# A change to a kernel

A Trainium2 kernel in raw Bass. Each change is traced through the code before it is run; then its result is given, and at the end why.

## The inputs

From the reference program:

~~~python
kernel_name = 'mk_decoder_postln_d1_seqx_r4_3b5641'
~~~

The reference program's inputs, by name, type and shape:

~~~text
x: float32 [8, 512, 256]
ctx_1024: float32 [8, 512, 256]
L0_attn_w_qkv: float32 [768, 256]
L0_attn_w_proj: float32 [256, 256]
L0_attn_b_proj: float32 [256]
L0_attn_rel_bias_table: float32 [32, 16]
L0_ffn_centroids: float32 [8, 256]
L0_ffn_ln_g: float32 [8, 256]
L0_ffn_ln_b: float32 [8, 256]
L0_ffn_w1: float32 [8, 1024, 256]
L0_ffn_b1: float32 [8, 1024]
L0_ffn_w2: float32 [8, 256, 1024]
L0_ffn_b2: float32 [8, 256]
~~~

## The kernel

This version passes the check below. Parts that the changes do not touch are left out, as marked.

~~~python
import concourse.bass as bass
import numpy as np
from concourse import mybir
from concourse.alu_op_type import AluOpType as ALU
from contextlib import ExitStack
ACT = mybir.ActivationFunctionType
AX = mybir.AxisListType
F32 = mybir.dt.float32
F32R = mybir.dt.float32r
I32 = mybir.dt.int32
BF16 = mybir.dt.bfloat16
U32 = mybir.dt.uint32
B, N, C = 8, 512, 256
H, D = 16, 16
P = 128
NC = N // P
DC = C // P
G = H // 4
EPS = 1e-5
E, F = 8, 1024
T_ALL = B * N
# ... lines 22 to 52 left out
def wait(eng, s, value, passed=None):
    if isinstance(value, int):
        if value > 0:
            eng.wait_ge(s, value)
        return
    eng.wait_ge(s, value)
    if passed is not None:
        eng.sem_inc(passed, 1)
def self_attention(nc, io, scratch, kst, qst, vals, passed):
    sp_passed, pe_passed, dve_passed, pool_passed = passed
    ctx = ExitStack()
    sb = lambda name, shape, dt=F32: ctx.enter_context(nc.sbuf_tensor(name, shape, dt))
    sem = lambda name: ctx.enter_context(nc.semaphore(name))
    with ctx:
# ... lines 67 to 81 left out
        w_out = sb("w_out", [P, G, C])
# ... lines 83 to 94 left out
        onrm = sb("onrm", [P, G, N])
        xr = sb("xr", [P, NC, C])
        x1 = sb("x1", [P, NC, C])
# ... lines 98 to 104 left out
        ms = [ctx.enter_context(nc.psum_tensor(f"ms{i}", [P, N], F32)) for i in range(2)]
        with ExitStack() as c0:
# ... lines 107 to 116 left out
            with tmp:
# ... lines 118 to 124 left out
                far_mask = onrm[0:2, :, :]
                norm_sel_f32 = probs[:, 1, 3, :].rearrange("p (i m) -> p i m", i=4)
                reverse = x1[:, 0, 0:P]
                flip_banks = (ot[0], ot[1], ms[0], ms[1])
# ... lines 129 to 135 left out
                def _(sp):
# ... lines 137 to 147 left out
                    sp.dma_start(w_out[:], io["w_projT"].rearrange("g p n -> p g n")).then_inc(ld_w, 16)
# ... lines 149 to 154 left out
                    sp.dma_start(scratch["rel"][0], rel_row).then_inc(st_rel, 16)
                    sp.dma_start(scratch["rel"][1], rel_back).then_inc(st_rel, 16)
                    sp.wait_ge(st_rel, 32)
                    rel = scratch["rel"]
                    sp.dma_start(strip[:], bass.AP(rel.tensor, 0, [[1, P], [SPAN, H], [1, BAND]])).then_inc(ld_strip, 16)
                    sp.wait_ge(far_hi, 1)
                    sp.wait_ge(far_lo, 1)
                    far = scratch["far"]
# ... lines 163 to 165 left out
                    sp.dma_start(strip_rows[:], bass.AP(rel.tensor, H * SPAN, [[1, P], [SPAN, H], [1, BAND]])).then_inc(ld_strip_rows, 16)
                    sp.wait_ge(cleared, 2)
                    sp.dma_start(qst[CONST_ROW:SHIFT_ROW].bitcast(F32), far.rearrange("c s h n -> (c s) h n")).then_inc(ld_far, 16)
                    sp.dma_start(scratch["zero"], qst[ROWS - 2:ROWS, 0:4, :].bitcast(F32)).then_inc(ld_far, 16)
# ... lines 170 to 173 left out
                def _(pe):
                    pe.wait_ge(ld_tab, 96)
                    nc.tensor.matmul(ms[0][0:H, 0:SPAN], table, onehot, start=True, stop=True)
                    nc.tensor.matmul(ms[1][0:H, 0:SPAN], table, onehot_back, start=True, stop=True).then_inc(rel_mm, 1)
# ... lines 178 to 200 left out
                def _(dve):
                    dve.wait_ge(rel_mm, 1)
                    nc.vector.tensor_scalar(rel_row, ms[0][0:H, 0:SPAN], 1.0 / SELF_SCALE, None, ALU.mult)
                    nc.vector.tensor_scalar(rel_back, ms[1][0:H, 0:SPAN], 1.0 / SELF_SCALE, None, ALU.mult).then_inc(rel_sb, 1)
# ... lines 205 to 224 left out
                def _(pool):
# ... lines 226 to 228 left out
                    nc.gpsimd.partition_all_reduce(table_max, table_abs, BUCKETS, bass.bass_isa.ReduceOp.max).then_inc(table_done, 1)
                    pool.wait_ge(table_done, 1)
                    nc.gpsimd.tensor_scalar(table_big[:], table_max, SAFE_BIAS, 1e30, ALU.is_gt, ALU.mult)
        qk_mm, qk_hi, qk_lo, v_mm, v_nat, v_ready = (sem(n) for n in (
            "qk_mm", "qk_hi", "qk_lo", "v_mm", "v_nat", "v_ready"))
        st_parts = [sem("st_q"), sem("st_k")]
        ld_slot = [sem(f"ld_slot{g}") for g in range(G)]
        scored, biased, exped, summed, ot_read, on_ready = (sem(n) for n in (
            "scored", "biased", "exped", "summed", "ot_read", "on_ready"))
        turn1, norm1, norm2 = sem("turn1"), sem("norm1"), sem("norm2")
        out_mm, out_read, have_stat, have_mv, have_rstd, have_x1 = (sem(n) for n in (
            "out_mm", "out_read", "have_stat", "have_mv", "have_rstd", "have_x1"))
        xt_mm, xt_hi, xt_lo = sem("xt_mm"), sem("xt_hi"), sem("xt_lo")
        st_x1, st_xp = sem("st_x1"), [sem("st_xp0"), sem("st_xp1")]
# ... lines 243 to 255 left out
        BLOCKS = G * NC
        UNITS = 4 * BLOCKS
        qkp = scratch["qk"]
# ... lines 259 to 264 left out
        def _(sp):
            def store_parts(b, i):
                for g in (2 * (i // 2), 2 * (i // 2) + 1):
                    wait(sp, ld_slot[g], SLOT_LOADS * b, sp_passed)
                wait(sp, qk_lo, 4 * b + i + 1, sp_passed)
                sp.dma_start(qkp[i % 2, :, P * (i // 2):P * (i // 2) + P].rearrange("s p n -> p s n"),
                             parts[i % 2][:].bitcast(F32)).then_inc(st_parts[i % 2], 16)
            def load_slot(b, g):
                wait(sp, scored, UNITS * (b - 1) + 16 * (g + 1), sp_passed)
                for s in st_parts:
                    wait(sp, s, 16 * (2 * b + g // 2 + 1), sp_passed)
# ... lines 276 to 281 left out
                sp.dma_start(qst[SHIFT_ROW:SHIFT_ROW + 2, 4 * g:4 * g + 4, :].bitcast(F32), scratch["zero"]).then_inc(ld_slot[g], 16)
            def put_maxima(b):
                flag = sp.value_load(general[0:1, 0:1], min_val=0, max_val=1)
                with sp.If(flag > 0):
                    wait(sp, split_max, b + 1, sp_passed)
                    sp.dma_start(scratch["shift"][0], shift_hi).then_inc(st_shift, 16)
                    sp.dma_start(scratch["shift"][1], shift_lo).then_inc(st_shift, 16)
                    wait(sp, st_shift, 32 * (b + 1), sp_passed)
                    for g in range(G):
                        wait(sp, ld_slot[g], SLOT_LOADS * (b + 1), sp_passed)
                    sp.dma_start(qst[SHIFT_ROW:SHIFT_ROW + 2].bitcast(F32), scratch["shift"]).then_inc(ld_shift, 16)
                with sp.Else():
                    sp.sem_inc(st_shift, 32)
                    sp.sem_inc(ld_shift, 16)
            def body(b, before, behind):
                wait(sp, flagged, b + 1, sp_passed)
                put_maxima(b)
# ... lines 299 to 311 stand in the diff
                if behind:
                    wait(sp, v_mm, 2 * (b + 2), sp_passed)
                    sp.dma_start(xT[:], io["xT"][bass.ds((b + 2) % B, 1)].rearrange("o (c p) n -> p (o c) n", p=P)).then_inc(ld_xT, 16)
                    load_slot(b + 1, 2)
                    wait(sp, st_ctx, 32 * (b + 1), sp_passed)
                    sp.dma_start(ctxT[:], io["ctxT"][bass.ds(b + 1, 1)].rearrange("o (c p) n -> p (o c) n", p=P)).then_inc(ld_ctx, 16)
                if before:
                    for i in (1, 0):
                        wait(sp, xt_lo, 2 * (b - 1) + 2 - i, sp_passed)
                        sp.dma_start(scratch["x1_parts"][bass.ds(b - 1, 1), :, P * i:P * i + P].rearrange("o s p n -> p (o s) n"), xparts[i][:].bitcast(F32)).then_inc(st_xp[i], 16)
                if behind:
# ... lines 323 to 325 left out
            for g in range(G):
# ... lines 327 to 330 left out
            sp.wait_ge(have_x1, B)
            sp.dma_start(scratch["x1"][B - 1].rearrange("(c p) n -> p c n", p=P), x1[:]).then_inc(st_x1, 16)
            for i in (1, 0):
                wait(sp, xt_lo, 2 * (B - 1) + 2 - i, sp_passed)
                sp.dma_start(scratch["x1_parts"][B - 1, :, P * i:P * i + P].rearrange("s p n -> p s n"), xparts[i][:].bitcast(F32)).then_inc(st_xp[i], 16)
            sp.wait_ge(st_x1, 16 * B)
# ... lines 337 to 341 left out
        def _(pe):
# ... lines 343 to 351 left out
            def weigh(b, k):
                g, c = divmod(k, NC)
                if c == 0:
                    pe.wait_ge(v_ready, G * b + g + 1)
                    wait(pe, ot_read, G * b + g - 1)
# ... lines 357 to 360 left out
                last.then_inc(summed, 1)
            def project_qk(b, i):
                if i == 0:
                    wait(pe, ld_xT, 16 * b)
                    wait(pe, norm_read, b)
                    wait(pe, out_read, 2 * (b - 2) + 1)
                if i == 1:
                    wait(pe, out_read, 2 * (b - 2) + 2)
                wait(pe, qk_lo, 4 * b + i - 1)
                col = C * (i % 2) + P * (i // 2)
                for d in range(DC):
                    last = nc.tensor.matmul(ms[i % 2][:], w_qkv[:, d, col:col + P], xT[:, d, :],
                                            start=(d == 0), stop=(d == DC - 1))
                last.then_inc(qk_mm, 1)
            def project_v(b, i):
                wait(pe, qk_lo, 4 * b + 2 + i + 1)
                for t in range(2):
                    for d in range(DC):
                        tok = P * (2 * i + t)
# ... lines 380 to 396 stand in the diff
                    wait(pe, norm_read, b + 3 if not (isinstance(b, int) and b >= B - 2) else B)
                wait(pe, v_nat, 2 * (b + 2) + i + 1 if not (isinstance(b, int) and b >= B - 2) else 2 * B)
                for t in range(NC):
                    last = nc.tensor.transpose(ms[i][:, P * t:P * t + P], x1[:, t, P * i:P * i + P], ident[:])
                last.then_inc(xt_mm, 1)
            def square_norms(b):
                wait(pe, v_nat, 2 * b + 1)
                pe.wait_ge(squared, 4 * (b + 1))
                for i in range(4):
                    last = nc.tensor.matmul(ms[0][:], norm_sel[:, i, :], squares[:, i, :], start=(i == 0), stop=(i == 3))
                last.then_inc(norm_mm, 1)
            def find_maxima(b):
                flag = pe.value_load(general[0:1, 0:1], min_val=0, max_val=1)
                with pe.If(flag > 0):
                    for g in range(G):
# ... lines 412 to 424 left out
                    pe.wait_ge(ld_shift, 16 * (b + 1))
                with pe.Else():
                    pe.sem_inc(row_mm, ROW_UNITS)
                    pe.sem_inc(turned_max, 1)
            def body(b, before, behind):
                wait(pe, flagged, b + 1, pe_passed)
                find_maxima(b)
                for k in range(BLOCKS):
                    scores(b, k)
                    if k > 0:
# ... lines 435 to 447 stand in the diff
            for i in range(4):
                project_qk(0, i)
            for i in range(2):
                project_v(0, i)
# ... lines 452 to 459 stand in the diff
        def _(act):
            def exps(b, k):
                for j in range(4):
                    act.wait_ge(biased, UNITS * b + 4 * k + j + 1)
                    if j == 0:
                        wait(act, summed, BLOCKS * b + k - 1)
                    nc.scalar.activation(probs[:, k % 2, j, :], sc[j][:], ACT.Exp, scale=SELF_SCALE).then_inc(exped, 1)
            def high_qk(b, i):
                act.wait_ge(qk_mm, 4 * b + i + 1)
                wait(act, st_parts[i % 2], 16 * (2 * b + i // 2))
                if i == 0:
                    wait(act, norm_mm, b)
                nc.scalar.activation(squares[:, i, :], ms[i % 2][:], ACT.Square).then_inc(squared, 1)
                nc.scalar.activation(parts[i % 2][:, 0, :], ms[i % 2][:], ACT.Copy).then_inc(qk_hi, 1)
            def keep_v(b, i):
                act.wait_ge(v_mm, 2 * b + i + 1)
                wait(act, v_ready, G * b)
                nc.scalar.activation(vnat[:, 2 * i:2 * i + 2, :].rearrange("p t c -> p (t c)"), ms[i][:], ACT.Copy).then_inc(v_nat, 1)
            def high_x1(b, i):
                act.wait_ge(xt_mm, 2 * b + 2 - i)
                wait(act, st_xp[i], 16 * b)
# ... lines 481 to 493 stand in the diff
                keep_v(0, i)
            batches(act, body)
            for i in (1, 0):
# ... lines 497 to 519 stand in the diff
            def low_qk(b, i):
                dve.wait_ge(qk_hi, 4 * b + i + 1)
                nc.vector.tensor_tensor(parts[i % 2][:, 1, :], ms[i % 2][:], parts[i % 2][:, 0, :].bitcast(F32),
                                        ALU.subtract).then_inc(qk_lo, 1)
            def low_x1(b, i):
                dve.wait_ge(xt_hi, 2 * b + 2 - i)
                nc.vector.tensor_tensor(xparts[i][:, 1, :], ms[i][:], xparts[i][:, 0, :].bitcast(F32),
                                        ALU.subtract).then_inc(xt_lo, 1)
            def add_x(b, i):
                dve.wait_ge(out_mm, 2 * b + i + 1)
                dve.wait_ge(xb_ready, b + 1)
# ... lines 531 to 549 stand in the diff
                nc.vector.tensor_reduce(norm_max[:], ms[0][:], AX.X, ALU.max).then_inc(norm_read, 1)
            def find_maxima(b):
                flag = dve.value_load(general[0:1, 0:1], min_val=0, max_val=1)
                with dve.If(flag > 0):
                    wait(dve, turned_max, b)
                    for h in range(H):
                        for t in range(NC):
                            n = NC * h + t
                            lo, hi, at = band_of(t)
                            dve.wait_ge(row_mm, ROW_UNITS * b + n + 1)
# ... lines 560 to 565 left out
                    dve.wait_ge(shift_hi_ready, b + 1)
                    nc.vector.scalar_tensor_tensor(out=shift_lo.bitcast(F32R), in0=sc[0][0:H, :], scalar=-1.0, in1=shift_hi,
                                                   op0=ALU.mult, op1=ALU.subtract).then_inc(split_max, 1)
                    wait(dve, st_shift, 32 * (b + 1), dve_passed)
                with dve.Else():
                    dve.sem_inc(row_band, ROW_UNITS)
                    dve.sem_inc(row_max, ROW_UNITS)
                    dve.sem_inc(shift_hi_ready, 1)
                    dve.sem_inc(split_max, 1)
            def body(b, before, behind):
# ... lines 576 to 604 stand in the diff
        def _(pool):
            def copy_v(b, g):
                wait(pool, v_nat, 2 * (b + 1), pool_passed)
                wait(pool, summed, BLOCKS * (b - 1) + NC * (g + 1), pool_passed)
                nc.gpsimd.tensor_copy(vals[:, :, 4 * g:4 * g + 4, 0:D],
                                      vnat[:, :, 4 * D * g:4 * D * g + 4 * D].rearrange("p c (h d) -> p c h d", d=D)).then_inc(v_ready, 1)
            def x_and_bias(b):
                wait(pool, ld_xnat, 16 * b, pool_passed)
                wait(pool, out_read, 2 * b, pool_passed)
                nc.gpsimd.tensor_tensor(xb[:], xnat[:], bias_out[:].rearrange("p (o n) -> p o n", o=1).to_broadcast([P, NC, C]),
                                        ALU.add).then_inc(xb_ready, 1)
            def inverse_deviation(b):
# ... lines 617 to 619 left out
                wait(pool, have_x1, b, pool_passed)
                nc.gpsimd.tensor_tensor(rstd[:], veps[:], minus_half[:], ALU.pow).then_inc(have_rstd, 1)
# ... lines 622 to 627 left out
            def decide(b):
# ... lines 629 to 631 left out
                nc.gpsimd.partition_all_reduce(norm_all[:], norm_side[:], P, bass.bass_isa.ReduceOp.max).then_inc(norm_reduced, 1)
# ... lines 633 to 635 left out
                if not isinstance(b, int) or b > 0:
# ... lines 637 to 640 left out
            def body(b, before, behind):
                copy_v(b, G - 1)
                x_and_bias(b)
                if before:
                    inverse_deviation(b - 1)
                split_ctx(b)
                if behind:
                    for g in range(G - 1):
# ... lines 649 to 651 left out
            for g in range(G - 1):
# ... lines 653 to 655 left out
def cross_attention(nc, io, scratch, kst, qst, vals, plan, passed):
    sp_passed, pe_passed, dve_passed, pool_passed = passed
    ctx = ExitStack()
    sb = lambda name, shape, dt=F32: ctx.enter_context(nc.sbuf_tensor("x_" + name, shape, dt))
    sem = lambda name: ctx.enter_context(nc.semaphore("x_" + name))
    with ctx:
# ... lines 662 to 664 left out
        x1 = sb("x1", [P, NC, C])
# ... lines 666 to 668 left out
        onrm = sb("onrm", [P, G, N])
# ... lines 670 to 713 left out
        ms = [ctx.enter_context(nc.psum_tensor(f"x_ms{i}", [P, N], F32)) for i in range(2)]
        with ExitStack() as c0:
# ... lines 716 to 720 left out
            def _(sp):
                sp.dma_start(vnat[:], io["ctx"][0].rearrange("(c p) n -> p c n", p=P)).then_inc(ld, 16)
                sp.dma_start(x1[:], scratch["x1"][0].rearrange("(c p) n -> p c n", p=P)).then_inc(ld, 16)
# ... lines 724 to 734 left out
                sp.dma_start(scratch["tokens"].rearrange("(p n) o -> p (n o)", p=P), pad[:]).then_inc(st_pad, 16)
# ... lines 736 to 748 left out
        ld_slot = [sem(f"ld_slot{g}") for g in range(G)]
        scored, exped, summed, ot_read, on_ready = (sem(n) for n in ("scored", "exped", "summed", "ot_read", "on_ready"))
        norm1, norm2 = sem("norm1"), sem("norm2")
        out_mm, out_read, have_stat, have_mv, veps_ready, have_rstd, have_x2 = (sem(n) for n in (
            "out_mm", "out_read", "have_stat", "have_mv", "veps_ready", "have_rstd", "have_x2"))
        xt_mm, xt_read, aff_mm, aff_read, pre_mm, pre_read = (sem(n) for n in (
            "xt_mm", "xt_read", "aff_mm", "aff_read", "pre_mm", "pre_read"))
# ... lines 756 to 765 left out
        BLOCKS = G * NC
        UNITS = 4 * BLOCKS
# ... lines 768 to 777 left out
        def _(sp):
            def load_slot(b, g):
                wait(sp, scored, UNITS * (b - 1) + 16 * (g + 1), sp_passed)
                for dst, name, order in ((kst, "ctx_parts", (0, 1, 0)), (qst, "x1_parts", (0, 0, 1))):
                    for r, part in enumerate(order):
                        src = scratch[name][bass.ds(b, 1), part, 64 * g:64 * g + 64].rearrange("o (h d) n -> d (o h) n", d=D)
                        sp.dma_start(dst[D * r:D * r + D, 4 * g:4 * g + 4, :].bitcast(F32), src).then_inc(ld_slot[g], 16)
                sp.dma_start(qst[SHIFT_ROW:SHIFT_ROW + 2, 4 * g:4 * g + 4, :].bitcast(F32), scratch["zero"]).then_inc(ld_slot[g], 16)
            def put_maxima(b):
                flag = sp.value_load(general[0:1, 0:1], min_val=0, max_val=1)
                with sp.If(flag > 0):
                    wait(sp, split_max, b + 1, sp_passed)
                    sp.dma_start(scratch["shift"][0], shift_hi).then_inc(st_shift, 16)
                    sp.dma_start(scratch["shift"][1], shift_lo).then_inc(st_shift, 16)
                    wait(sp, st_shift, 32 * (b + 1), sp_passed)
                    for g in range(G):
                        wait(sp, ld_slot[g], SLOT_LOADS * (b + 1), sp_passed)
                    sp.dma_start(qst[SHIFT_ROW:SHIFT_ROW + 2].bitcast(F32), scratch["shift"]).then_inc(ld_shift, 16)
# ... lines 796 to 798 left out
            def store_x2(b):
                wait(sp, weighed, b + 1, sp_passed)
                sp.dma_start(scratch["x2"][bass.ds(b, 1)].rearrange("o (c p) n -> p (o c) n", p=P), x2[:]).then_inc(st_x2, 16)
            def body(b, before, behind):
                wait(sp, flagged, b + 1, sp_passed)
                put_maxima(b)
                if behind:
                    wait(sp, v_ready, G * (b + 1), sp_passed)
                    sp.dma_start(vnat[:], io["ctx"][bass.ds(b + 1, 1)].rearrange("o (c p) n -> p (o c) n", p=P)).then_inc(ld_v, 16)
                if before:
                    wait(sp, out_read, NC * b, sp_passed)
                    sp.dma_start(x1[:], scratch["x1"][bass.ds(b, 1)].rearrange("o (c p) n -> p (o c) n", p=P)).then_inc(ld_x1, 16)
                if behind:
                    for g in range(3):
                        load_slot(b + 1, g)
                if before:
                    store_x2(b - 1)
                if behind:
                    load_slot(b + 1, 3)
            for g in range(G):
# ... lines 819 to 824 left out
        def _(pe):
# ... lines 826 to 834 left out
            def weigh(b, k):
                g, c = divmod(k, NC)
                if c == 0:
                    pe.wait_ge(v_ready, G * b + g + 1)
                    wait(pe, ot_read, G * b + g - 1)
# ... lines 840 to 843 left out
                last.then_inc(summed, 1)
            def turn_out(b, t):
                if t == 0:
                    pe.wait_ge(on_ready, G * (b + 1))
# ... lines 848 to 851 left out
                for g in range(G):
                    last = nc.tensor.transpose(ms[t % 2][:, P * g:P * g + P], onrm[:, g, P * t:P * t + P], ident[:])
                last.then_inc(out_mm, 1)
            def turn_x2(b, i):
                pe.wait_ge(have_x2, b + 1)
                pe.wait_ge(out_read, NC * b + 3 + i)
                for t in range(NC):
                    last = nc.tensor.transpose(ms[i][:, P * t:P * t + P], x2[:, t, P * i:P * i + P], ident[:])
                last.then_inc(xt_mm, 1)
            def affinities(b):
                pe.wait_ge(xt_read, 2 * (b + 1))
                for t in range(NC):
                    for d in range(DC):
                        last = nc.tensor.matmul(ms[0][:, E * t:E * t + E], x2T[:, d, P * t:P * t + P], centroids[:, d, :],
                                                start=(d == 0), stop=(d == DC - 1))
                last.then_inc(aff_mm, 1)
            def count_experts(b):
                pe.wait_ge(chose, b + 1)
                flat = chosen[:].rearrange("p t e -> p (t e)")
                nc.tensor.matmul(ms[1][:, 0:NC * E], earlier[:], flat, start=True, stop=True)
                nc.tensor.matmul(ms[1][:, NC * E:2 * NC * E], ones[:], flat, start=True, stop=True).then_inc(pre_mm, 1)
            def find_maxima(b):
                flag = pe.value_load(general[0:1, 0:1], min_val=0, max_val=1)
                with pe.If(flag > 0):
                    for g in range(G):
# ... lines 877 to 893 left out
            def body(b, before, behind):
                wait(pe, flagged, b + 1, pe_passed)
                find_maxima(b)
                for k in range(BLOCKS):
# ... lines 898 to 900 left out
                    elif before:
                        weigh(b - 1, BLOCKS - 1)
                    if before and 2 <= k < 6:
                        turn_out(b - 1, k - 2)
                    if before and k in (9, 10):
                        turn_x2(b - 1, k - 9)
                    if before and k == 12:
                        affinities(b - 1)
                    if before and k == 14:
                        count_experts(b - 1)
            batches(pe, body)
            weigh(B - 1, BLOCKS - 1)
# ... lines 913 to 919 left out
        def _(act):
            def exps(b, k):
                for j in range(4):
                    act.wait_ge(scored, UNITS * b + 4 * k + j + 1)
                    if j == 0:
                        wait(act, summed, BLOCKS * b + k - 1)
                    nc.scalar.activation(probs[:, k % 2, j, :], sc[j][:], ACT.Exp, scale=CROSS_SCALE).then_inc(exped, 1)
            def keep_x2T(b, i):
                act.wait_ge(xt_mm, 2 * b + i + 1)
                wait(act, aff_mm, b)
                nc.scalar.activation(x2T[:, i, :], ms[i][:], ACT.Copy).then_inc(xt_read, 1)
# ... lines 931 to 934 left out
            def body(b, before, behind):
                for k in range(BLOCKS):
                    exps(b, k)
                    if before and k in (10, 11):
                        keep_x2T(b - 1, k - 10)
                    if before and k == 13:
# ... lines 941 to 946 left out
        def _(dve):
            def normalise(b, g):
                n = G * b + g
                dve.wait_ge(summed, BLOCKS * b + NC * (g + 1))
                nc.vector.transpose(turned[:].rearrange("p q f -> p (q f)"), ot[g % 2][:]).then_inc(ot_read, 1)
                dve.wait_ge(ot_read, n + 1)
                nc.vector.reciprocal(rden[:], turned[:, :, D]).then_inc(norm1, 1)
                dve.wait_ge(norm1, n + 1)
                nc.vector.tensor_tensor(normed[:], turned[:], rden[:].rearrange("p (q o) -> p q o", o=1).to_broadcast([P, 4 * NC, 32]),
                                        ALU.mult).then_inc(norm2, 1)
                dve.wait_ge(norm2, n + 1)
                if g == 0:
                    wait(dve, out_mm, NC * b)
                nc.vector.transpose(onrm[:, g, :], normed[:].rearrange("p q f -> p (q f)")).then_inc(on_ready, 1)
            def add_x(b, t):
                dve.wait_ge(out_mm, NC * b + t + 1)
                wait(dve, ld_x1, 16 * b)
                wait(dve, have_x2, b)
                nc.vector.tensor_tensor(xr[:, t, :].rearrange("p (h d) -> p h d", d=D),
                                        ms[t % 2][:].rearrange("p (h f) -> p h f", f=32)[:, :, 0:D],
                                        x1[:, t, :].rearrange("p (h d) -> p h d", d=D), ALU.add).then_inc(out_read, 1)
                dve.wait_ge(out_read, NC * b + t + 1)
                nc.vector.bn_stats(stats[:, t, :], xr[:, t, :]).then_inc(have_stat, 1)
                wait(dve, have_stat, NC * b + t + 1, dve_passed)
                nc.vector.bn_aggr(mv[:, t, :], stats[:, t, :]).then_inc(have_mv, 1)
            def norm_x(b):
                dve.wait_ge(have_rstd, b + 1)
                wait(dve, st_x2, 16 * b)
                wait(dve, xt_mm, 2 * b)
                for t in range(NC):
                    last = nc.vector.tensor_scalar(x2[:, t, 0:C], xr[:, t, :], mv[:, t, 0:1], rstd[:, t:t + 1], ALU.subtract, ALU.mult)
                last.then_inc(have_x2, 1)
            def choose(b):
                dve.wait_ge(aff_mm, b + 1)
                wait(dve, pre_read, b)
                aff = ms[0][:, 0:NC * E].rearrange("p (t e) -> p t e", e=E)
# ... lines 983 to 998 left out
            def give_places(b):
                dve.wait_ge(pre_mm, b + 1)
                all_of = ms[1][:, NC * E:2 * NC * E].rearrange("p (t e) -> p t e", e=E)
# ... lines 1002 to 1009 left out
                nc.vector.tensor_tensor(rank[:], ms[1][:, 0:NC * E].rearrange("p (t e) -> p t e", e=E), counts[:, 0:NC, :],
# ... lines 1011 to 1077 left out
            def body(b, before, behind):
# ... lines 1079 to 1081 left out
                for k in range(BLOCKS):
                    if k == 0 and before:
                        normalise(b - 1, G - 1)
                    if before and 3 <= k < 7:
                        add_x(b - 1, k - 3)
                    if k in (6, 9, 12):
                        normalise(b, k // 3 - 2)
                    if before and k == 8:
                        norm_x(b - 1)
                    if behind and k == 9:
                        ctx_norms(b + 1)
                    if before and k == 13:
                        choose(b - 1)
                    if before and k == 15:
# ... lines 1096 to 1098 left out
            normalise(B - 1, G - 1)
            for t in range(NC):
                add_x(B - 1, t)
            norm_x(B - 1)
# ... lines 1103 to 1106 left out
        def _(pool):
            def copy_v(b, g):
                wait(pool, ld_v, 16 * b, pool_passed)
                wait(pool, summed, BLOCKS * (b - 1) + NC * (g + 1), pool_passed)
                nc.gpsimd.tensor_copy(vals[:, :, 4 * g:4 * g + 4, 0:D],
                                      vnat[:, :, 4 * D * g:4 * D * g + 4 * D].rearrange("p c (h d) -> p c h d", d=D)).then_inc(v_ready, 1)
            def inverse_deviation(b):
# ... lines 1114 to 1117 left out
                nc.gpsimd.tensor_tensor(rstd[:], veps[:], minus_half[:], ALU.pow).then_inc(have_rstd, 1)
            def decide(b):
                wait(pool, norm_read, b + 1, pool_passed)
                nc.gpsimd.partition_all_reduce(norm_all[:], norm_max[:], P, bass.bass_isa.ReduceOp.max).then_inc(norm_reduced, 1)
                wait(pool, norm_reduced, b + 1, pool_passed)
                if not isinstance(b, int) or b > 0:
# ... lines 1124 to 1127 left out
            def list_tokens(b):
# ... lines 1129 to 1132 left out
                for t in range(NC):
                    nc.gpsimd.indirect_dma_start(
                        out=scratch["tokens"], out_offset=bass.IndirectOffsetOnAxis(ap=place_i[:, t:t + 1].bitcast(U32), axis=0),
                        in_=ids[:, t:t + 1], in_offset=None).then_inc(st_ids, 16)
            def body(b, before, behind):
                copy_v(b, G - 1)
                if before:
                    inverse_deviation(b - 1)
                if behind:
                    decide(b + 1)
                    for g in range(G - 1):
                        copy_v(b + 1, g)
                if before:
                    list_tokens(b - 1)
            decide(0)
            for g in range(G - 1):
# ... lines 1149 to 1152 left out
def expert_ffn(nc, io, scratch, plan, passed):
    sp_passed, pe_passed, dve_passed, pool_passed = passed
# ... lines 1155 to 1161 left out
    with ctx:
# ... lines 1163 to 1198 left out
        out_mm, have_gated, have_res, st_o, mv_out_ready, veps_out, have_rstd_out, have_out, st_out = (sem(n) for n in (
            "out_mm", "have_gated", "have_res", "st_o", "mv_out_ready", "veps_out", "have_rstd_out", "have_out", "st_out"))
# ... lines 1201 to 1211 left out
        def tiles(eng, step, finish):
# ... lines 1213 to 1228 left out
        def _(sp):
# ... lines 1230 to 1233 left out
            def load_ids(i, s, n):
                wait(sp, gathered[s], 16 * NC * n, sp_passed)
                sp.dma_start(get_ids[s][:], list_of[bass.ds(where(i), 1)].rearrange("l p n -> (l p) n")).then_inc(ld_get[s], 16)
            def load_params(i, s):
                wait(sp, have_y, i - 1, sp_passed)
                sp.dma_start(par[s][:], io["params"][bass.ds(expert_of(i), 1)].rearrange("o p n -> (o p) n")).then_inc(ld_par, 16)
            def load_put(i):
                wait(sp, st_out, 16 * NC * i, sp_passed)
                sp.dma_start(put_ids[:], list_of[bass.ds(where(i), 1)].rearrange("l p n -> (l p) n")).then_inc(ld_put, 16)
            def step(i, s, n):
                load_params(i + 1, 1 - s)
                if not isinstance(i, int) or i > 0:
                    load_put(i - 1)
                load_ids(i + 2, s, n + 1)
                load_w(i + 2, s)
            def load_w(i, s):
                wait(sp, w1_lo_ready, i - 1, sp_passed)
                wait(sp, w2_lo_ready, i - 1, sp_passed)
                e = expert_of(i)
                for m in range(2):
                    sp.dma_start(raw[s][:, m, :], io["w_all"][bass.ds(e, 1), :, m].rearrange("o p n -> (o p) n")).then_inc(ld_w[s], 16)
# ... lines 1255 to 1259 left out
            sp.dma_start(par[0][:], io["params"][bass.ds(expert_of(0), 1)].rearrange("o p n -> (o p) n")).then_inc(ld_par, 16)
# ... lines 1261 to 1263 left out
            wait(sp, st_out, 16 * NC * count, sp_passed)
            wait(sp, ld_par, 16 * (count + 1), sp_passed)
            for s in range(2):
                wait(sp, ld_w[s], 32 * ((count + 3 - s) // 2), sp_passed)
                wait(sp, ld_get[s], 16 * ((count + 3 - s) // 2), sp_passed)
        @block.tensor
        def _(pe):
# ... lines 1271 to 1304 left out
            def turn_out(i):
# ... lines 1306 to 1308 left out
                for t in range(NC):
# ... lines 1310 to 1312 left out
                    if t % 2:
                        last.then_inc(out_mm, 1)
            def step(i, s, n):
                for f in range(FC):
                    ffn1(i, s, f)
                    if f >= LAG:
                        ffn2(i, s, f - LAG)
                    if f == 1 and (not isinstance(i, int) or i > 0):
                        turn_out(i - 1)
                    if f == 4:
                        turn_in(i + 1)
                for f in range(FC - LAG, FC):
                    ffn2(i, s, f)
# ... lines 1326 to 1329 left out
        def _(act):
# ... lines 1331 to 1351 left out
            def keep_y(i, s):
                act.wait_ge(y_mm, FC * (i + 1))
                wait(act, out_mm, 2 * i)
# ... lines 1355 to 1357 left out
            def gate(i, s):
                for t in range(NC):
                    act.wait_ge(out_mm, 2 * i + t // 2 + 1)
# ... lines 1361 to 1366 left out
            def step(i, s, n):
                for f in range(FC):
                    relu(i, s, f)
                    if f == 2 and (not isinstance(i, int) or i > 0):
                        gate(i - 1, 1 - s)
                    if f in (1, 3):
                        split_w(i + 1, 1 - s, n + s, f // 2)
                    if f == 5:
                        scale_in(i + 1, 1 - s)
                keep_y(i, s)
# ... lines 1377 to 1381 left out
        def _(dve):
# ... lines 1383 to 1429 left out
            def step(i, s, n):
                later = not isinstance(i, int) or i > 0
                for f in range(FC):
                    low_h(i, f)
                    if f == 0:
                        norm_in(i + 1, 1 - s, n + s)
                    if f == 1:
                        hat_in(i + 1, 1 - s)
                    if later and f == 2:
                        norm_out(i - 1, 1 - s)
                    if f == 3:
                        keep_rows(i + 1, 1 - s)
                    if later and f == 4:
                        hat_out(i - 1)
                    if f == 5:
                        low_in(i + 1, 1 - s)
                    if f == 6:
                        low_w2(i + 1, 1 - s)
# ... lines 1448 to 1457 left out
        def _(pool):
# ... lines 1459 to 1475 left out
            def rstd_of(i, mv, mv_ready, veps_ready, rstd, used, have_rstd):
# ... lines 1477 to 1480 left out
                nc.gpsimd.tensor_tensor(rstd[:], veps[:], minus_half[:], ALU.pow).then_inc(have_rstd, 1)
                wait(pool, have_rstd, i + 1, pool_passed)
# ... lines 1483 to 1488 left out
            def step(i, s, n):
                rstd_of(i + 1, mv_in, mv_in_ready, veps_in, rstd_in, have_xhat, have_rstd_in)
                low_w1(i + 1, 1 - s)
                if not isinstance(i, int) or i > 0:
                    rstd_of(i - 1, mv_out, mv_out_ready, veps_out, rstd_out, have_out, have_rstd_out)
                    scatter(i - 1)
                gather(i + 2, s, n + 1)
# ... lines 1496 to 1502 left out
def decoder_layer(nc, io, scratch):
    with ExitStack() as stack:
        passed = [stack.enter_context(nc.semaphore(name + "_passed")) for name in ("sp", "pe", "dve", "pool")]
# ... lines 1506 to 1546 left out
SCRATCH = dict(
    rel=[2, H, SPAN], zero=[2, 4, N], shift=[2, H, N], far=[NC, 2, H, N], qk=[2, 2, C, N], x1=[B, N, C],
    x1_parts=[B, 2, C, N], ctx_parts=[B, 2, C, N], x2=[B, N, ROW])
def kernel(**inputs):
# ... lines 1551 to 1557 left out
    scratch = {n: nc.dram_tensor("s_" + n, shape, F32, kind="Internal").ap() for n, shape in SCRATCH.items()}
    scratch["tokens"] = nc.dram_tensor("s_tokens", [E * T_ALL, 1], I32, kind="Internal").ap()
    decoder_layer(nc, io, scratch)
    return run_bass_kernel_spmd(nc, [arrays], core_ids=[0]).results[0]["out"]
~~~

## The check

Each version is built for the chip and then run in the instruction-level simulator with its race detector on. The run must end, and the outputs must be finite and agree with the reference within bounds. A version can fail by a data race, a semaphore race, a deadlock, NaN or inf, wrong values, a read of memory that it has not written, or a refusal by the build. The simulator fills memory that was never written with NaN and refuses most reads of bytes that still belong to an earlier tile. The race detector takes semaphore waits and drains, with what follows from them, as order. Queue order serves between TensorE's matmuls and transposes, except in the row-tile case below; on another engine it does not order a compute instruction's write after an earlier compute instruction's read, whatever the distance. It also counts as data races, when nothing orders them, two engines on one PSUM bank and 32-partition quadrant, reads included; two matmuls from different row tiles of one tiling mode into one bank and quadrant; and two Pool instructions in which different Q7 cores both read or both write the same 16 partitions, the cores being counted from each operand's start partition. A wait on an engine's compute instruction covers its earlier compute instructions. Most reads of SBUF or PSUM bytes last written under another tensor's name are refused, padding included.

## Change 1, to the kernel above

~~~diff
--- before.py
+++ after.py
@@ -299,13 +299,14 @@
                 if before:
                     wait(sp, xb_ready, b, sp_passed)
                     sp.dma_start(xnat[:], io["x"][bass.ds(b, 1)].rearrange("o (c p) n -> p (o c) n", p=P)).then_inc(ld_xnat, 16)
-                    wait(sp, have_x1, b, sp_passed)
-                    sp.dma_start(scratch["x1"][bass.ds(b - 1, 1)].rearrange("o (c p) n -> p (o c) n", p=P), x1[:]).then_inc(st_x1, 16)
                 if behind:
                     for i in range(4):
                         store_parts(b + 1, i)
                     load_slot(b + 1, 0)
                     load_slot(b + 1, 1)
+                if before:
+                    wait(sp, have_x1, b, sp_passed)
+                    sp.dma_start(scratch["x1"][bass.ds(b - 1, 1)].rearrange("o (c p) n -> p (o c) n", p=P), x1[:]).then_inc(st_x1, 16)
                 wait(sp, ctx_split, b + 1, sp_passed)
                 for part, src in enumerate((ctx_hi[:].bitcast(F32), ctxT[:])):
                     sp.dma_start(scratch["ctx_parts"][bass.ds(b, 1), part].rearrange("o (c p) n -> p (o c) n", p=P), src).then_inc(st_ctx, 16)
@@ -380,17 +381,18 @@
                         last = nc.tensor.matmul(ms[i][:, C * t:C * t + C], xT[:, d, tok:tok + P],
                                                 w_qkv[:, d, 2 * C:3 * C], start=(d == 0), stop=(d == DC - 1))
                 last.then_inc(v_mm, 1)
-            def project_out(b, i):
-                if i == 0:
+            def project_out(b, t):
+                if t == 0:
                     pe.wait_ge(on_ready, G * (b + 1))
-                wait(pe, v_nat, 2 * (b + 1) + i + 1 if not (isinstance(b, int) and b == B - 1) else 2 * B)
-                wait(pe, xt_lo, 2 * b)
-                for t in range(2):
-                    for g in range(G):
-                        tok = P * (2 * i + t)
-                        last = nc.tensor.matmul(ms[i][:, C * t:C * t + C], onrm[:, g, tok:tok + P], w_out[:, g, :],
-                                                start=(g == 0), stop=(g == G - 1))
-                last.then_inc(out_mm, 1)
+                i = t // 2
+                if t % 2 == 0:
+                    wait(pe, v_nat, 2 * (b + 1) + i + 1 if not (isinstance(b, int) and b == B - 1) else 2 * B)
+                    wait(pe, xt_lo, 2 * b)
+                for g in range(G):
+                    last = nc.tensor.matmul(ms[i][:, C * (t % 2):C * (t % 2) + C], onrm[:, g, P * t:P * t + P], w_out[:, g, :],
+                                            start=(g == 0), stop=(g == G - 1))
+                if t % 2:
+                    last.then_inc(out_mm, 1)
             def turn_x1(b, i):
                 pe.wait_ge(have_x1, b + 1)
                 if i == 0:
@@ -435,13 +437,13 @@
                         weigh(b, k - 1)
                     elif before:
                         weigh(b - 1, BLOCKS - 1)
-                    if before and k in (2, 3):
+                    if before and 2 <= k < 6:
                         project_out(b - 1, k - 2)
-                    if behind and 5 <= k < 9:
-                        project_qk(b + 1, k - 5)
-                    if behind and k in (9, 10):
-                        project_v(b + 1, k - 9)
-                    if behind and k == 11:
+                    if behind and 6 <= k < 10:
+                        project_qk(b + 1, k - 6)
+                    if behind and k in (10, 11):
+                        project_v(b + 1, k - 10)
+                    if behind and k == 12:
                         square_norms(b + 1)
                     if before and k in (12, 13):
                         turn_x1(b - 1, 13 - k)
@@ -452,8 +454,8 @@
             square_norms(0)
             batches(pe, body)
             weigh(B - 1, BLOCKS - 1)
-            for i in range(2):
-                project_out(B - 1, i)
+            for t in range(NC):
+                project_out(B - 1, t)
             for i in (1, 0):
                 turn_x1(B - 1, i)
         @block.scalar
@@ -481,13 +483,13 @@
                 nc.scalar.activation(xparts[i][:, 0, :], ms[i][:], ACT.Copy).then_inc(xt_hi, 1)
             def body(b, before, behind):
                 for k in range(BLOCKS):
-                    exps(b, k)
-                    if behind and 6 <= k < 10:
-                        high_qk(b + 1, k - 6)
-                    if behind and k in (10, 11):
-                        keep_v(b + 1, k - 10)
+                    if behind and 7 <= k < 11:
+                        high_qk(b + 1, k - 7)
+                    if behind and k in (11, 12):
+                        keep_v(b + 1, k - 11)
                     if before and k in (13, 14):
                         high_x1(b - 1, 14 - k)
+                    exps(b, k)
             for i in range(4):
                 high_qk(0, i)
             for i in range(2):
@@ -497,23 +499,25 @@
                 high_x1(B - 1, i)
         @block.vector
         def _(dve):
-            def add_band(b, k):
+            def add_band(b, k, heads):
                 g, c = divmod(k, NC)
                 lo, hi, at = band_of(c)
-                for j in range(4):
+                for j in heads:
                     dve.wait_ge(scored, UNITS * b + 4 * k + j + 1)
                     nc.vector.tensor_tensor(sc[j][:, lo:hi], sc[j][:, lo:hi], strip[:, 4 * g + j, at:at + hi - lo],
                                             ALU.add).then_inc(biased, 1)
-            def normalise(b, g):
-                n = G * b + g
-                dve.wait_ge(summed, BLOCKS * b + NC * (g + 1))
+            def turn_sums(b, g):
+                wait(dve, summed, BLOCKS * b + NC * (g + 1))
                 nc.vector.transpose(turned[:].rearrange("p q f -> p (q f)"), ot[g % 2][:]).then_inc(ot_read, 1)
-                dve.wait_ge(ot_read, n + 1)
+            def invert_sums(b, g):
+                dve.wait_ge(ot_read, G * b + g + 1)
                 nc.vector.reciprocal(rden[:], turned[:, :, D]).then_inc(norm1, 1)
-                dve.wait_ge(norm1, n + 1)
+            def divide_sums(b, g):
+                dve.wait_ge(norm1, G * b + g + 1)
                 nc.vector.tensor_tensor(normed[:], turned[:], rden[:].rearrange("p (q o) -> p q o", o=1).to_broadcast([P, 4 * NC, 32]),
                                         ALU.mult).then_inc(norm2, 1)
-                dve.wait_ge(norm2, n + 1)
+            def turn_back(b, g):
+                dve.wait_ge(norm2, G * b + g + 1)
                 if g == 0:
                     wait(dve, out_mm, 2 * b)
                 nc.vector.transpose(onrm[:, g, :], normed[:].rearrange("p q f -> p (q f)")).then_inc(on_ready, 1)
@@ -531,19 +535,23 @@
                 wait(dve, have_x1, b)
                 two = slice(2 * i, 2 * i + 2)
                 nc.vector.tensor_tensor(xr[:, two, :], ms[i][:].rearrange("p (t c) -> p t c", t=2), xb[:, two, :], ALU.add).then_inc(out_read, 1)
+            def take_stats(b, i):
                 dve.wait_ge(out_read, 2 * b + i + 1)
                 for t in range(2 * i, 2 * i + 2):
                     nc.vector.bn_stats(stats[:, t, :], xr[:, t, :]).then_inc(have_stat, 1)
+            def merge_stats(b, i):
                 wait(dve, have_stat, 4 * b + 2 * i + 2, dve_passed)
                 for t in range(2 * i, 2 * i + 2):
                     nc.vector.bn_aggr(mv[:, t, :], stats[:, t, :]).then_inc(have_mv, 1)
-            def norm_x(b):
-                dve.wait_ge(have_rstd, b + 1)
-                wait(dve, st_x1, 16 * b)
-                wait(dve, xt_mm, 2 * b)
-                for t in range(NC):
+            def norm_x(b, i):
+                if i == 0:
+                    dve.wait_ge(have_rstd, b + 1)
+                    wait(dve, st_x1, 16 * b)
+                    wait(dve, xt_mm, 2 * b)
+                for t in range(2 * i, 2 * i + 2):
                     last = nc.vector.tensor_scalar(x1[:, t, :], xr[:, t, :], mv[:, t, 0:1], rstd[:, t:t + 1], ALU.subtract, ALU.mult)
-                last.then_inc(have_x1, 1)
+                if i == 1:
+                    last.then_inc(have_x1, 1)
             def norms_max(b):
                 dve.wait_ge(norm_mm, b + 1)
                 wait(dve, norm_sided, b)
@@ -576,29 +584,68 @@
                 wait(dve, flagged, b + 1, dve_passed)
                 find_maxima(b)
                 for k in range(BLOCKS):
-                    add_band(b, k)
-                    if k == 0 and before:
-                        normalise(b - 1, G - 1)
-                    if k in (4, 8, 12):
-                        normalise(b, k // 4 - 1)
-                    if before and k in (3, 4):
-                        add_x(b - 1, k - 3)
+                    add_band(b, k, (0, 1))
+                    if before and k == 1:
+                        divide_sums(b - 1, G - 1)
+                    if before and k == 4:
+                        add_x(b - 1, 0)
+                    if k == 5:
+                        turn_sums(b, 0)
                     if before and k == 6:
-                        norm_x(b - 1)
-                    if behind and 6 <= k < 10:
-                        low_qk(b + 1, k - 6)
-                    if behind and k == 12:
+                        add_x(b - 1, 1)
+                    if k == 7:
+                        turn_back(b, 0)
+                    if before and k in (8, 10):
+                        (merge_stats if k == 8 else norm_x)(b - 1, 1 if k == 8 else 0)
+                    if k == 9:
+                        turn_sums(b, 1)
+                        invert_sums(b, 1)
+                    if before and k == 11:
+                        norm_x(b - 1, 1)
+                    if k == 12:
+                        turn_back(b, 1)
+                    if behind and k == 13:
                         norms_max(b + 1)
+                    if k == 14:
+                        turn_sums(b, 2)
+                        invert_sums(b, 2)
+                    if k == 15:
+                        divide_sums(b, 2)
+                    add_band(b, k, (2, 3))
+                    if before and k == 0:
+                        turn_sums(b - 1, G - 1)
+                        invert_sums(b - 1, G - 1)
+                    if before and k == 1:
+                        turn_back(b - 1, G - 1)
+                    if before and k == 4:
+                        take_stats(b - 1, 0)
+                    if k == 5:
+                        invert_sums(b, 0)
+                        if before:
+                            merge_stats(b - 1, 0)
+                    if k == 6:
+                        divide_sums(b, 0)
+                        if before:
+                            take_stats(b - 1, 1)
+                    if behind and 7 <= k < 11:
+                        low_qk(b + 1, k - 7)
+                    if k == 11:
+                        divide_sums(b, 1)
                     if before and k in (13, 14):
                         low_x1(b - 1, 14 - k)
+                    if k == 15:
+                        turn_back(b, 2)
             for i in range(4):
                 low_qk(0, i)
             norms_max(0)
             batches(dve, body)
-            normalise(B - 1, G - 1)
+            for step in (turn_sums, invert_sums, divide_sums, turn_back):
+                step(B - 1, G - 1)
             for i in range(2):
-                add_x(B - 1, i)
-            norm_x(B - 1)
+                for step in (add_x, take_stats, merge_stats):
+                    step(B - 1, i)
+            for i in range(2):
+                norm_x(B - 1, i)
             for i in (1, 0):
                 low_x1(B - 1, i)
         @block.gpsimd
~~~

### Trace

Step 1. The diff in order, facts only.
- SP `body`: the store of `x1` (wait `have_x1`, inc `st_x1`) moves behind `store_parts(b+1, 0..3)` and `load_slot(b+1, 0/1)`.
- PE `project_out(b, t)`: one 128-token quarter per call into `ms[t//2]`, columns `C*(t%2)`; `out_mm` after t=1 and t=3.
- PE `body`: project_out at k=2..5, project_qk 6..9, project_v 10..11, square_norms 12; the tail loops over t.
- ACT `body`: high_qk at 7..10, keep_v at 11..12, and these plus high_x1 now precede `exps(b, k)`.
- DVE: `add_band` takes heads; `normalise` becomes turn_sums, invert_sums, divide_sums, turn_back (`turned`, `rden`, `normed`, `onrm`, `ot`); add_x loses its statistics to take_stats and merge_stats; norm_x is halved; body and tail are rearranged.

Step 2. SP move. Does `norm_x` or the parts store starve? ACT `high_qk(b+1,2)` at k=9 waits `st_parts[0]` for 16*(2b+3), which is store_parts(b+1,0). That store needs `qk_lo` 4b+5 (DVE k=7) and batch b's slots. It no longer sits behind `have_x1` b, whose increment now comes at DVE k=11. `norm_x(b-1,0)` waits `st_x1` 16*(b-1), the store issued in SP body b-1. The moved store needs only scored 64b+32, the four part stores and `have_x1` b. No cycle.

Step 3. project_out groups. t=0 and t=1 share bank `ms[0]`, each with start=True. By the Trainium skill, a first matmul clears has_written bits over the whole bank, not data. Group t=0 has ended after its G matmuls before t=1 starts, so no open sum is lost. With b=1: `out_mm` is 1 after k=3 and 2 after k=5; add_x(0,0) at DVE k=4 waits 1, add_x(0,1) at k=6 waits 2. Counts agree with `2*b+i+1`.

Step 4. Who used `ms[i]` before project_out(b-1)? Batch b's keep_v(i) is covered by `v_nat` 2b+i+1 and low_x1(b-2) by `xt_lo` 2(b-1). norms_max(b) ran at DVE k=13 of the previous body; `on_ready` 4b comes from a later DVE instruction, so the wait covers it, for b=1 too. t=1 and t=3 need no wait of their own.

Step 5. ms chain in body b.
- project_qk(b+1,0), PE k=6: `out_read` 2b-1, from DVE k=4. project_qk(b+1,1), k=7: `out_read` 2b, from DVE k=6.
- project_qk 2 and 3 at k=8,9 wait `qk_lo` 4b+5 and 4b+6, from DVE k=7,8.
- project_v at k=10,11 waits 4b+7 and 4b+8, from DVE k=9,10.
- ACT high_qk at k=7..10 uses PE k=6..9; keep_v at 11,12 uses PE 10,11.
- square_norms at PE 12 waits `v_nat` 2b+3 (ACT k=11).
- turn_x1(b-1,1) at PE 12 waits `have_x1` b (DVE 11) and `v_nat` 2b+4 (ACT 12, ahead of exps 12).
- turn_x1(b-1,0) at PE 13 waits `norm_read` b+2, from DVE k=13 between the head pairs.

Step 6. Does ACT's new order close a cycle at k=13 or 14? high_x1(b-1,1) precedes exps(b,13) and needs PE 12, which has no need of exps 13. high_x1(b-1,0) precedes exps(b,14) and needs PE 13's turn, which needs norms_max; that needs `norm_mm` from PE 12 and heads 0 and 1 of block 13 scored. low_x1 at DVE 13,14 then follows `xt_hi`. Every arrow points back to an earlier point. The opening lines of `scores` are left out; a wait there for the previous block's exps leaves this order intact.

Step 7. DVE work between the head pairs: does any wait need heads 2,3 of that same k?
- k=5 turn_sums(b,0): `summed` 16b+4, weigh(b,3) at PE k=4.
- k=6 add_x: PE k=5, whose weigh(b,4) needs exps 4.
- k=9 turn_sums(b,1): weigh(b,7) at PE 8, after exps 7.
- k=10 norm_x: `have_rstd` b from Pool, after merge_stats at k=8 and x_and_bias(b), which needs `out_read` 2b from k=6.
- k=14 turn_sums(b,2): weigh(b,11) at PE 12.
None does. `biased` still rises in j order 0,1,2,3, so `4*k+j+1` names the right head.

Step 8. Freeing `ot`. weigh(b,8) at PE 9 waits `ot_read` 4b+1 (DVE 5). weigh(b,12) at PE 13 waits 4b+2 (DVE 9). weigh(b+1,0) at PE 1 waits 4b+3 (DVE 14). weigh(b+1,4) at PE 5 waits 4b+4 (DVE k=0 of the next body). Each turn precedes its wait.

Step 9. Temporaries, since the parts are now far apart. Order on DVE: group 3 of b-1 at k=0,0,1,1; group 0 at 5,5,6,7; group 1 at 9,9,11,12; group 2 at 14,14,15,15. Groups never interleave. Could turn_sums overwrite `turned` under divide_sums? turn_back between them waits `norm2` n+1, the divide's own increment. `rden` is covered by the same wait. `normed` is read by turn_back n and rewritten by divide n+1, which waits `norm1`, incremented by a later DVE instruction; that covers the read. `onrm[:,0]` is rewritten at k=7 after `out_mm` 2b, i.e. project_out(b-1,3) at PE 5; later groups follow it.

Step 10. Statistics. take_stats(b-1,0) at k=4 brings `have_stat` to 4(b-1)+2; merge_stats 0 at k=5 waits exactly that. take_stats 1 at k=6 gives 4b; merge 1 at k=8 waits 4b. The `out_read` waits precede each read of `xr`. Overwriting `xr` waits `have_x1` b-1, now incremented only after the second half of norm_x, which covers the first half and the old `mv` reads. norm_x(b-1,1) has no waits, but half 0 has already waited on the same queue for `have_rstd`, `st_x1` and `xt_mm`. Lines 617-619, with Pool's wait on `have_mv`, are left out; its count is still four a batch.

Step 11. ACT overwrites. `parts[0]` half 0 is rewritten after `st_parts`, whose store waited `qk_lo`; `vnat` after `v_ready` 4(b+1), Pool's copy_v(b,3) at the head of its body; `probs` keeps its `summed` wait.

Step 12. Edges. For b=0 `before` is false; project_qk(1,0) waits `out_read` -1, an int that `wait` skips. At b=7 no project_qk or project_v runs; turn_x1(6,·) waits `v_nat` 16 and `norm_read` 8, both final. Tail: the four steps for (7,3), then project_out(7,0..3) with `v_nat` 16 and `xt_lo` 14 (from DVE k=13,14 of body 7), both add_x groups, norm_x halves giving `have_x1` 8, turns with xt counts 15 and 16. All close. The unprinted body of `find_maxima` touches buffers that cannot be checked here; turn_back(b,2) still ends before it in DVE order.

Step 13. Nothing found. No new operand shape beyond slices of existing ones arises. The riskiest change is ACT waiting on projections ahead of exps while SP must store parts before `have_x1`; the moved `wait(sp, have_x1, b, sp_passed)` behind `store_parts` closes it. The riskiest new access is the late divide_sums(b,1) reading `turned`, closed by turn_back's `norm2` wait before the next turn_sums. The forecast is a pass, with residual risk in the omitted lines.

Verdict before the run: it passes the check (chance of passing: 88 in 100).

### Result

The version passed the check.

## Why change 1 passed

A near version deadlocked:

~~~text
DeadlockException: Deadlock detected!
simulate(): machine quiescent with 10 timeline(s) still parked — deadlock:
  Core 0: SP waits for DVE, DVE waits for ACT, ACT waits for SP.
  The program has branches, so an instruction said to be still to come may never run.
  Core 0: SP is stuck at I-475 (EventSemaphore, just before kernel.py:303): have_x1 (Sem152) is 0 and must be >= 1. DVE I-4196 (TensorScalarPtr, kernel.py:551) would add 1, but comes 19 instructions after I-4161, where DVE is stuck; 2 more instructions would add to it.
[cut]
~~~

From that version to this one:

~~~diff
--- before.py
+++ after.py
@@ -300,6 +300,4 @@
                     wait(sp, xb_ready, b, sp_passed)
                     sp.dma_start(xnat[:], io["x"][bass.ds(b, 1)].rearrange("o (c p) n -> p (o c) n", p=P)).then_inc(ld_xnat, 16)
-                    wait(sp, have_x1, b, sp_passed)
-                    sp.dma_start(scratch["x1"][bass.ds(b - 1, 1)].rearrange("o (c p) n -> p (o c) n", p=P), x1[:]).then_inc(st_x1, 16)
                 if behind:
                     for i in range(4):
@@ -307,4 +305,7 @@
                     load_slot(b + 1, 0)
                     load_slot(b + 1, 1)
+                if before:
+                    wait(sp, have_x1, b, sp_passed)
+                    sp.dma_start(scratch["x1"][bass.ds(b - 1, 1)].rearrange("o (c p) n -> p (o c) n", p=P), x1[:]).then_inc(st_x1, 16)
                 wait(sp, ctx_split, b + 1, sp_passed)
                 for part, src in enumerate((ctx_hi[:].bitcast(F32), ctxT[:])):
~~~

The riskiest point is a cycle of three queues around `have_x1`. In this version `norm_x(b - 1, 1)`, which increments it, runs at DVE k=11, behind `low_qk` at k=7..10. `low_qk(b+1, 2)` at k=9 waits `qk_hi`. ACT's `high_qk(b+1, 2)`, also at k=9, first does `wait(act, st_parts[i % 2], 16 * (2 * b + i // 2))`, which for batch b+1 is 16*(2b+3). Only `store_parts(b+1, 0)` on SP brings that count.

The near version issued `wait(sp, have_x1, b, sp_passed)` ahead of the `store_parts` loop. Its message shows SP at `have_x1` 0, needing 1, with "SP waits for DVE, DVE waits for ACT, ACT waits for SP". That is b=1. The message does not name the other two waits; likely they are ACT on `st_parts[0]` >= 80 and DVE on `qk_hi` >= 11.

In this version the part stores and two `load_slot` calls come first, and the `have_x1` wait follows them, so ACT and DVE reach k=11. The earlier passing kernel could keep the wait first because `norm_x` ran at k=6, ahead of that k's `low_qk`. The rule comes from the code: a queue stops at its first unmet wait, so nothing that the awaited increment depends on may stand behind it.

On a chip. No chip run of this version is shown, and a pass in the simulator leaves that open.

The trace in hindsight. The forecast was right. Step 2 decided it, and step 13 names the same order as the riskiest.

One false phrase, in step 2: the moved store "needs only scored 64b+32, the four part stores and `have_x1` b". On the SP queue it also stands behind `wait(sp, flagged, b + 1, sp_passed)`, `put_maxima(b)` and `wait(sp, xb_ready, b, sp_passed)`. The conclusion stands.

Steps 6, 10 and 12 lean on left-out lines: the start of `scores`, Pool's handling of `have_mv`, and parts of `find_maxima`. The simulator pass settles those doubts for the simulated run.

To carry over. When an increment such as `have_x1` is moved later on its engine, list what that engine now waits for before it, and what the producers of those waits themselves wait for, and check on every other queue that waits for it that nothing the increment depends on in this way stands behind the wait.
